# A change to a kernel

A Trainium2 kernel in raw Bass for eight cores. Each change is traced through the code before it is run; then its result is given, and at the end why.

## The inputs

From the reference program:

~~~python
kernel_name = 'mk_seq_postln_d1_jaxref_1024_e2a92d'
~~~

The reference program's inputs, by name, type and shape, before any split over the cores:

~~~text
L0_attn_x: float32 [1, 16384, 1024]
L0_attn_time_mix_k: float32 [1, 1, 1024]
L0_attn_time_mix_v: float32 [1, 1, 1024]
L0_attn_time_mix_r: float32 [1, 1, 1024]
L0_attn_time_decay: float32 [16, 64]
L0_attn_time_first: float32 [16, 64]
L0_attn_Wk: float32 [1024, 1024]
L0_attn_Wv: float32 [1024, 1024]
L0_attn_Wr: float32 [1024, 1024]
L0_attn_Wo: float32 [1024, 1024]
L0_attn_ln_g: float32 [1024]
L0_attn_ln_b: float32 [1024]
L0_ffn_gate_w: float32 [8, 1024]
L0_ffn_w_up: float32 [8, 2048, 1024]
L0_ffn_w_down: float32 [8, 1024, 2048]
L0_ffn_expert_bias: float32 [8]
~~~

## The kernel

This version passes the check below. Parts that the changes do not touch are left out, as marked.

~~~python
import contextlib
import numpy as np
import concourse.bass as bass
import concourse.mybir as mybir
from concourse.bass_utils import run_bass_kernel_spmd
F32 = mybir.dt.float32
BF16 = mybir.dt.bfloat16
I32 = mybir.dt.int32
U8 = mybir.dt.uint8
AF = mybir.ActivationFunctionType
ALU = mybir.AluOpType
AX = mybir.AxisListType
NCORES = 8
C = 1024
KC = 8
TC = 2048
WARM = 512
TT = 512
NT = 1 + TC // TT
# ... lines 20 to 46 left out
class Signal:
    def __init__(self, sem, known):
        self.sem = sem
# ... lines 50 to 52 left out
    def up(self, *event, step=1):
        self.n += step
        self.found[event] = self.n
        return self.sem, step
    def at(self, *event):
        return self.known[event] if self.known is not None else 1
def view(t, first, *dims, partitions=128):
# ... lines 60 to 70 stand in the diff
def build_once(known):
    nc = bass.Bass("TRN2", target_bir_lowering=False)
    xt_d = nc.dram_tensor("xt", [NT, 128, KC * (TT + 1)], F32, kind="ExternalInput").ap()
    xr_d = nc.dram_tensor("xr", [TC, C], F32, kind="ExternalInput").ap()
    wk_d = nc.dram_tensor("wk", [128, KC * C], F32, kind="ExternalInput").ap()
# ... lines 76 to 82 left out
    x1_d = nc.dram_tensor("x1", [TC, C], BF16, kind="Internal").ap()
    y_d = nc.dram_tensor("y", [NBLK * 128, C], BF16, kind="Internal").ap()
    st = contextlib.ExitStack()
    with st:
        def sb(name, shape, dt):
            return st.enter_context(nc.sbuf_tensor(name, shape, dt))
        W8 = sb("W8", [128, NSLOT * QE * 2], U8)
        XTN = KC * (TT + 1)
# ... lines 91 to 95 left out
        SMALL = sb("SMALL", [128, 96], F32)
# ... lines 97 to 111 left out
        RT = sb("RT", [128, 320], F32)
        EX = sb("EX", [128, 112], F32)
# ... lines 114 to 125 left out
        SL = 2 * QE
# ... lines 127 to 133 left out
        ZX = W8[:, 5 * SL:6 * SL].bitcast(F32).rearrange("p (j c) -> p j c", j=4)
        X1B = W8[:, 6 * SL:6 * SL + 8192].bitcast(BF16).rearrange("p (n c) -> p n c", n=4)
        GT = W8[:, 6 * SL + 8192:6 * SL + 12288].bitcast(F32).rearrange("p (k t) -> p k t", k=KC)
# ... lines 137 to 157 left out
        U = [st.enter_context(nc.psum_tensor(f"U{i}", [128, 1024], F32)) for i in range(4)]
        P = [U[i // 2][:, (i % 2) * 512:(i % 2) * 512 + 512] for i in range(8)]
        PB = [p.bitcast(BF16) for p in P]
        sg = {s: Signal(st.enter_context(nc.semaphore(s)), known and known[s]) for s in SIGNALS}
        sem = {s: st.enter_context(nc.semaphore(s)) for s in LOADS}
# ... lines 163 to 166 left out
        xrsem = [sem["d_xr0"], sem["d_xr1"], sem["d_xr2"], sem["d_xr3"]]
        def up(name, *event):
            return sg[name].up(*event)
        def at(name, *event):
            return sg[name].sem, sg[name].at(*event)
        def down_bank(n, half, b):
            return 5 + (4 * n + 2 * half + b) % 3
        V, S, T_, G, SY = nc.vector, nc.scalar, nc.tensor, nc.gpsimd, nc.sync
        blk = st.enter_context(nc.Block())
        LAST = NT - 1
        @blk.tensor
        def _(eng):
            def project(bank, w, x, mc):
                for kc in range(KC):
                    ins = T_.matmul(P[bank], w[:, kc, mc * 128:(mc + 1) * 128], x[:, kc, :],
                                    start=(kc == 0), stop=(kc == KC - 1))
                return ins
            def gate_round(t, m, bank):
                j, half = divmod(m, 2)
                eng.wait_ge(*at("a_x1", t, j))
                for i in range(4):
                    k = half * 4 + i
                    ins = T_.transpose(P[bank][:, i * 128:(i + 1) * 128],
# ... lines 190 to 196 stand in the diff
                for k in range(KC):
                    ins = T_.matmul(P[7][:, j * 8:(j + 1) * 8], GT[:, k, :],
                                    c("gate", k * 8, k * 8 + 8),
                                    start=(k == 0), stop=(k == KC - 1))
                ins.then_inc(*up("p_logit", t, j))
            def rank(t):
                eng.wait_ge(*at("v_pre", t))
                eng.wait_ge(*at("a_score", t))
                T_.matmul(P[7][:, 64:96], TRI, BOTH[:, :], start=True, stop=False)
                T_.matmul(P[7][:, 64:96], ONEB, PRE[:, :], start=False, stop=True
                          ).then_inc(*up("p_rank", t))
            def tokens(t):
                eng.wait_ge(*at("v_hot", t, "s"))
                for i in range(8):
                    ins = T_.matmul(P[1][:, 0:256], HIGH[:, i * 128:(i + 1) * 128], LOW[:, i, :],
                                    start=(i == 0), stop=(i == 7))
                ins.then_inc(*up("p_tok", t))
            def fold(mc):
                if mc == 0:
                    eng.wait_ge(sem["d_wo"], 16)
                    eng.wait_ge(*at("v_gb"))
                if mc < 4:
                    for kc in (2 * mc, 2 * mc + 1):
                        for n in range(2):
                            ins = T_.matmul(P[6 + n], GB[:, kc, :], WOS[:, kc, n * 512:(n + 1) * 512],
# ... lines 222 to 224 left out
                elif mc in (5, 6):
                    eng.wait_ge(*at("a_setup", "sums" if mc == 5 else "mean"))
                    for n in range(2):
                        ins = T_.matmul(P[6 + n], PICKG if mc == 5 else PICKB, SUMS[:, n * 512:(n + 1) * 512],
                                        start=True, stop=True)
                    ins.then_inc(*up("p_setup", "g" if mc == 5 else "b"))
            def attention(t):
                b = t % 2
                for mc in range(KC):
                    if mc == 0:
                        eng.wait_ge(sem["d_wk"], 16)
# ... lines 236 to 238 left out
                    if mc >= 2:
                        eng.wait_ge(*at("a_k", t, mc - 2))
                    elif t > 0:
                        eng.wait_ge(*at("a_k", t - 1, KC - 2 + mc))
# ... lines 243 to 245 left out
                    if mc == 0:
                        eng.wait_ge(sem["d_wv"], 16)
# ... lines 248 to 255 left out
                    if t > 0:
                        if mc == 0:
                            eng.wait_ge(sem["d_wr"], 16)
                            eng.wait_ge(*at("v_mixr", t, KC - 1))
                        if mc >= 2:
                            eng.wait_ge(*at("v_o", t, mc - 2))
                        if t > 1 and mc == 0:
                            eng.wait_ge(*at("v_z", t - 1, 3))
# ... lines 264 to 277 stand in the diff
                if t == 1:
                    eng.wait_ge(sem["d_cstb"], 16)
                for j in range(4):
                    for i, src in enumerate((O, OSQ)):
                        for kc in range(KC):
                            ins = T_.matmul(P[0][:, 2 * j + i:2 * j + i + 1],
# ... lines 284 to 286 left out
            def out_proj(t):
                if t == 1:
                    eng.wait_ge(*at("v_wo", KC - 1))
                for j in range(4):
                    if j >= 2:
                        eng.wait_ge(*at("v_z", t, j - 2))
                    for n in range(2):
                        for kc in range(KC):
                            ins = T_.matmul(P[2 + 2 * (j % 2) + n], O[:, kc, j * 128:(j + 1) * 128],
                                            WOT[:, kc, n * 512:(n + 1) * 512],
                                            start=(kc == 0), stop=(kc == KC - 1))
                    ins.then_inc(*up("p_wo", t, j))
# ... lines 299 to 307 stand in the diff
            rank(LAST - 1)
# ... lines 309 to 315 stand in the diff
                    eng.wait_ge(*at("v_st", LAST, "mean"))
                gate_round(LAST, m, bank)
                if m in (3, 5, 7):
                    logits(LAST, m // 2 - 1)
            logits(LAST, 3)
            tokens(LAST - 1)
            rank(LAST)
            T_.matmul(P[6][:, 0:8], ONEB, CUM[:, :], start=True, stop=True
                      ).then_inc(*up("p_count", 0))
            eng.wait_ge(*at("v_tok", LAST - 1))
            tokens(LAST)
            eng.wait_ge(*at("v_tab", "hot"))
            eng.wait_ge(*at("v_tab", "tok"))
            T_.matmul(P[0][:, 64:64 + NBLK], TOK[:, :], ONEHOT[:, :], start=True, stop=True
                      ).then_inc(*up("p_count", 2))
            T_.matmul(P[6][:, 16:16 + NBLK], c("erow"), ONEHOT[:, :], start=True, stop=True
# ... lines 332 to 344 left out
            def up_half(n, half):
# ... lines 346 to 348 left out
                for j in range(4 * half, 4 * half + 4):
# ... lines 350 to 353 left out
                    for hb in (2 * j, 2 * j + 1):
                        for k in range(KC):
                            ins = T_.matmul(P[j % 4][:, 256 * (hb % 2):256 * (hb % 2) + 256],
# ... lines 357 to 359 left out
            def down_half(n, half):
                w = weights(n, 2 + half).rearrange("p (k m) -> p k m", k=HC)
                for b in range(2):
                    if 4 * n + 2 * half + b >= 3:
                        eng.wait_ge(*at("v_yb", 4 * n + 2 * half + b - 3))
                    for k in range(HC):
                        ins = T_.matmul(P[down_bank(n, half, b)], HT[n % 2][:, k, b * 128:(b + 1) * 128],
# ... lines 367 to 383 left out
        def _(eng):
            def mix(t, kc, name, dst, tm):
# ... lines 386 to 389 left out
                V.scalar_tensor_tensor(dst[t % 2][:, kc, :], D[kc % 2], c(tm, kc, kc + 1),
                                       XT[:, kc, 0:TT], ALU.mult, ALU.add
                                       ).then_inc(*up(name, t, kc))
            def mixes(t, kc, which):
                if "k" in which:
                    mix(t, kc, "v_mixk", MK, "tmk")
                if "v" in which:
                    mix(t, kc, "v_mixv", MV, "tmv")
                if "r" in which and t > 0:
                    mix(t, kc, "v_mixr", MR, "tmr")
# ... lines 400 to 409 stand in the diff
                    eng.wait_ge(*at("v_state", t - 1, mc))
# ... lines 411 to 417 stand in the diff
                              ).then_inc(*up("v_state", t, mc))
# ... lines 419 to 425 stand in the diff
                        eng.wait_ge(*at("p_wo", t - 1, 3))
                    eng.wait_ge(*at("v_wkv", t, mc))
# ... lines 428 to 433 stand in the diff
                for kc in range(KC):
                    V.scalar_tensor_tensor(WOT[:, kc, :], WOS[:, kc, :], c("g", kc, kc + 1), MEANW,
                                           ALU.mult, ALU.subtract).then_inc(*up("v_wo", kc))
            MEAN, MSQ, VAR, STD, RSTD0 = [SMALL[:, 4 * i:4 * i + 4] for i in range(5)]
            def norm0(t):
                eng.wait_ge(*at("p_stat", t))
                V.tensor_scalar(MEAN, view(U[0], 0, [2, 4]), 1.0 / C, None, ALU.mult
                                ).then_inc(*up("v_st", t, "m"))
                V.tensor_scalar(VAR, view(U[0], 1, [2, 4]), 1.0 / C, LN_EPS, ALU.mult, ALU.add
# ... lines 443 to 447 left out
                eng.wait_ge(*at("a_root", t, "o"))
                V.reciprocal(RSTD0, STD).then_inc(*up("v_st", t, "r"))
                eng.wait_ge(*at("v_st", t, "r"))
            def zed(t, j):
                eng.wait_ge(*at("p_wo", t, j))
                eng.wait_ge(*at("g_x", t, j))
                V.scalar_tensor_tensor(ZX[:, j, :], U[1 + j % 2][:, :], RSTD0[:, j:j + 1], ZX[:, j, :],
                                       ALU.mult, ALU.add, accum_out=SMALL[:, 32 + j:33 + j]
                                       ).then_inc(*up("v_z", t, j))
            def norm1(t, j):
                s_, ss, mean, var, std, rstd, nmr, sq = [SMALL[:, 32 + 4 * i + j:33 + 4 * i + j]
# ... lines 459 to 461 left out
                eng.wait_ge(*at("a_sq", t, j))
                eng.wait_ge(*at("v_ln", t, j, "m"))
                V.tensor_tensor(sq, mean, mean, ALU.mult).then_inc(*up("v_ln", t, j, "sq"))
                V.tensor_scalar(var, ss, 1.0 / C, LN_EPS, ALU.mult, ALU.add
# ... lines 466 to 468 left out
            def norm1b(t, j):
                s_, ss, mean, var, std, rstd, nmr, sq = [SMALL[:, 32 + 4 * i + j:33 + 4 * i + j]
                                                         for i in range(8)]
                eng.wait_ge(*at("a_root", t, j))
# ... lines 473 to 476 left out
            SC = RT[:, 0:32]
            BI, EQ, PR, B2, DD, TM, TN = [RT[:, 32 * i:32 * i + 32] for i in range(1, 8)]
            M1, F1 = RT[:, 256:260], RT[:, 260:264]
            def by_e(a):
                return a.rearrange("p (j e) -> p j e", j=4)
            def spread(a, first, n=NE, j=4):
                return view(a, first, [1, j], [0, n])
            def top(t, src, dst, n):
                V.tensor_reduce(M1, by_e(src), AX.X, ALU.max).then_inc(*up("v_mask", t, n, "max"))
                eng.wait_ge(*at("v_mask", t, n, "max"))
                V.tensor_tensor(by_e(EQ), by_e(src), spread(RT, 256), ALU.is_equal
# ... lines 488 to 491 left out
                V.tensor_reduce(F1, by_e(PR), AX.X, ALU.max).then_inc(*up("v_mask", t, n, "first"))
                eng.wait_ge(*at("v_mask", t, n, "first"))
                V.tensor_tensor(by_e(dst), by_e(PR), spread(RT, 260), ALU.is_equal
                                ).then_inc(*up("v_mask", t, n, "one"))
                eng.wait_ge(*at("v_mask", t, n, "one"))
            def masks(t):
                q = (t - 1) * 32
                eng.wait_ge(*at("a_score", t))
                V.tensor_tensor(BI, SC, c("eb"), ALU.add).then_inc(*up("v_mask", t, "b"))
                eng.wait_ge(*at("v_mask", t, "b"))
                top(t, BI, MASK1[:, q:q + 32], 1)
                V.scalar_tensor_tensor(B2, MASK1[:, q:q + 32], NEG, BI, ALU.mult, ALU.add
                                       ).then_inc(*up("v_mask", t, "b2"))
                eng.wait_ge(*at("v_mask", t, "b2"))
                top(t, B2, MASK2[:, q:q + 32], 2)
                if t > 1:
                    eng.wait_ge(*at("p_rank", t - 1))
                V.tensor_tensor(BOTH[:, :], MASK1[:, q:q + 32], MASK2[:, q:q + 32], ALU.add
                                ).then_inc(*up("v_mask", t, "both"))
                V.tensor_copy(PRE[:, 0:8], CUM[:, :]).then_inc(*up("v_mask", t, "p0"))
                eng.wait_ge(*at("v_mask", t, "p0"))
                for j in range(1, 5):
                    dst = PRE[:, 8 * j:8 * j + 8] if j < 4 else CUM[:, :]
                    ins = V.tensor_tensor(dst, PRE[:, 8 * j - 8:8 * j], BOTH[:, 8 * j - 8:8 * j],
                                          ALU.add)
                    if j < 4:
                        ins.then_inc(*up("v_mask", t, "p", j))
# ... lines 519 to 530 stand in the diff
                V.tensor_tensor(DD, U[3][:, 512 + 64:512 + 96], c("ebase"), ALU.add
                                ).then_inc(*up("v_dst", t, "d"))
                eng.wait_ge(*at("v_dst", t, "d"))
                for i, (m, d, tmp) in enumerate(((MASK1, D1, TM), (MASK2, D2, TN))):
                    V.tensor_tensor(tmp, m[:, q:q + 32], DD, ALU.mult).then_inc(*up("v_dst", t, "m", i))
                    eng.wait_ge(*at("v_dst", t, "m", i))
                    V.tensor_reduce(d[:, 4 * t - 4:4 * t], by_e(tmp), AX.X, ALU.add
                                    ).then_inc(*up("v_dst", t, "s", i))
                for i, d in enumerate((D1, D2)):
                    eng.wait_ge(*at("v_dst", t, "s", i))
                    V.tensor_copy(LOI[:, 4 * i:4 * i + 4], d[:, 4 * t - 4:4 * t]
                                  ).then_inc(*up("v_dst", t, "i", i))
                eng.wait_ge(*at("v_dst", t, "i", 1))
                V.tensor_scalar(LOI[:, 8:16], LOI[:, 0:8], 127, None, ALU.bitwise_and
                                ).then_inc(*up("v_dst", t, "and"))
                eng.wait_ge(*at("v_dst", t, "and"))
                V.tensor_copy(HILO[:, 0:8], LOI[:, 8:16]).then_inc(*up("v_dst", t, "lo"))
                eng.wait_ge(*at("v_dst", t, "lo"))
                for i, d in enumerate((D1, D2)):
                    V.tensor_tensor(HILO[:, 8 + 4 * i:12 + 4 * i], d[:, 4 * t - 4:4 * t],
                                    HILO[:, 4 * i:4 * i + 4], ALU.subtract).then_inc(*up("v_dst", t, "hi", i))
                iota = view(CONST, CST["iota"][0], [0, 8], [1, 128])
                if t > 1:
                    eng.wait_ge(*at("p_tok", t - 1))
                V.tensor_tensor(LOW[:, :, 128:256], iota, view(HILO, 0, [1, 8], [0, 128]), ALU.is_equal
                                ).then_inc(*up("v_hot", t, "lo"))
                eng.wait_ge(*at("v_dst", t, "hi", 1))
                V.scalar_tensor_tensor(view(HIGH, 0, [128, 8], [1, 128]), iota, 128.0,
                                       view(HILO, 8, [1, 8], [0, 128]), ALU.mult, ALU.is_equal
                                       ).then_inc(*up("v_hot", t, "hi"))
                eng.wait_ge(*at("v_hot", t, "lo"))
                V.tensor_scalar(LOW[:, :, 0:128], LOW[:, :, 128:256], c("p"), None, ALU.mult
                                ).then_inc(*up("v_hot", t, "p"))
                eng.wait_ge(*at("v_hot", t, "p"))
                for i in range(2):
                    V.tensor_tensor(LOW[:, 4 * i:4 * i + 4, 128:256], LOW[:, 4 * i:4 * i + 4, 128:256],
                                    view(CONST, CST["sub"][0] + 4 * t - 4, [1, 4], [0, 128]), ALU.mult
                                    ).then_inc(*up("v_hot", t, "s") if i else up("v_hot", t, "s0"))
            def add_tokens(t):
                eng.wait_ge(*at("p_tok", t))
                if t == 1:
                    V.tensor_copy(TOKS[:, :], P[1][:, 0:256]).then_inc(*up("v_tok", t))
                else:
                    eng.wait_ge(*at("v_tok", t - 1))
                    V.tensor_tensor(TOKS[:, :], TOKS[:, :], P[1][:, 0:256], ALU.add
                                    ).then_inc(*up("v_tok", t))
            V.memset(ONES, 1.0).then_inc(*up("v_set", 0))
            V.memset(CUM[:, :], 0.0).then_inc(*up("v_set", 1))
            V.memset(EX[:, 16:17], float(NPAIR)).then_inc(*up("v_set", 2))
            eng.wait_ge(*at("v_set", 1))
            eng.wait_ge(sem["d_cst"], 16)
            for kc in range(KC):
                V.tensor_scalar(GB[:, kc, 0:64], ONES[:, 0:64], c("g", kc, kc + 1), None, ALU.mult
                                ).then_inc(*up("v_set", "g", kc))
                V.tensor_scalar(GB[:, kc, 64:128], ONES[:, 0:64], c("b", kc, kc + 1), None, ALU.mult
                                ).then_inc(*up("v_set", "b", kc))
            V.tensor_scalar(PICKG, ONES, c("ident", 0, 1), 1.0 / C, ALU.mult, ALU.mult
                            ).then_inc(*up("v_set", "pickg"))
            V.tensor_scalar(PICKB, ONES, c("ident", 64, 65), None, ALU.mult).then_inc(*up("v_gb"))
            for kc in range(KC):
                mixes(0, kc, "kv")
            eng.wait_ge(*at("a_dec"))
            for mc in range(KC):
                chain(0, mc)
            for t in range(1, NT):
                for mc in range(KC):
# ... lines 597 to 606 stand in the diff
                zed(t, 0)
                zed(t, 1)
                norm1(t, 0)
                zed(t, 2)
                norm1b(t, 0)
                norm1(t, 1)
                zed(t, 3)
# ... lines 614 to 625 stand in the diff
            places(LAST)
# ... lines 627 to 633 stand in the diff
            eng.wait_ge(*at("v_tab", "over"))
            V.tensor_reduce(ex(PAIRS), K8, AX.X, ALU.add).then_inc(*up("v_tab", "pairs"))
            eng.wait_ge(*at("v_tab", "pairs"))
            V.tensor_tensor(K9, view(EX, PAIRS, [0, 8], [1, 9]),
                            view(CONST, CST["lt"][0], [9, 8], [1, 9]), ALU.mult
                            ).then_inc(*up("v_tab", "lt"))
# ... lines 640 to 650 stand in the diff
            V.scalar_tensor_tensor(LEFT, ex(SEL, 1), -2.0, c("j"), ALU.mult, ALU.add
                                   ).then_inc(*up("v_tab", "left"))
            V.scalar_tensor_tensor(AT, ex(SEL + 1, 1), 2.0, c("j1"), ALU.mult, ALU.add
                                   ).then_inc(*up("v_tab", "at"))
            eng.wait_ge(*at("v_tab", "at"))
            V.scalar_tensor_tensor(PLACE, LEFT, 0.0, AT, ALU.is_lt, ALU.mult).then_inc(*up("v_tab", "place"))
            eng.wait_ge(*at("v_tab", "place"))
            V.tensor_scalar(ONEHOT[:, :], c("iota1"), PLACE, None, ALU.is_equal
                            ).then_inc(*up("v_tab", "hot"))
            add_tokens(LAST)
# ... lines 661 to 666 stand in the diff
            def pairs(first, a, b):
                return GROUP[:, first + a:first + b]
            FROM, SKIP, N = 0, NPAIR, NPAIR - 1
            V.tensor_copy(pairs(FROM, 0, NPAIR), view(U[3], 16, [2, NPAIR])).then_inc(*up("v_tab", "from"))
            eng.wait_ge(*at("v_tab", "from"))
            V.tensor_scalar(pairs(SKIP, 1, N), pairs(FROM, 1, N), 0.0, None, ALU.is_equal
                            ).then_inc(*up("v_tab", "empty"))
            V.tensor_tensor(RT[:, 1:SPLIT], pairs(FROM, 1, SPLIT), pairs(FROM, 0, SPLIT - 1), ALU.is_equal
                            ).then_inc(*up("v_tab", "again0"))
            V.tensor_tensor(RT[:, SPLIT:N], pairs(FROM, SPLIT, N), pairs(FROM, SPLIT + 1, NPAIR), ALU.is_equal
                            ).then_inc(*up("v_tab", "again1"))
            eng.wait_ge(*at("v_tab", "again1"))
            V.tensor_tensor(pairs(SKIP, 1, N), pairs(SKIP, 1, N), RT[:, 1:N], ALU.add).then_inc(*up("v_tab", "skip"))
            eng.wait_ge(*at("v_tab", "skip"))
            V.scalar_tensor_tensor(pairs(FROM, 1, N), pairs(SKIP, 1, N), 65536.0, pairs(FROM, 1, N),
                                   ALU.mult, ALU.add).then_inc(*up("v_tab", "row"))
            eng.wait_ge(*at("v_tab", "row"))
            V.tensor_tensor(WIDX[:, 16:16 * N].rearrange("p (n k) -> p n k", k=16),
                            view(GROUP, 1, [1, N - 1], [0, 16]),
                            view(CONST, CST["wrow"][0], [0, N - 1], [1, 16]), ALU.add
                            ).then_inc(*up("v_tab", "widx"))
            P8 = view(RT, 0, [8, NSUB], [1, 8])
            def tables():
                V.scalar_tensor_tensor(ex(BASE), ex(BEFORE), 256.0, c("e2k"), ALU.mult, ALU.subtract
                                       ).then_inc(*up("v_fin", "base"))
                eng.wait_ge(*at("v_fin", "base"))
            def positions(a, m, d, pi):
                V.tensor_tensor(P8, view(m, 0, [8, NSUB], [1, 8]), view(EX, BASE, [0, NSUB], [1, 8]), ALU.mult
                                ).then_inc(*up("v_fin", a, "x"))
                eng.wait_ge(*at("v_fin", a, "x"))
                V.tensor_reduce(RT[:, 128:128 + NSUB], P8, AX.X, ALU.add).then_inc(*up("v_fin", a, "base"))
                eng.wait_ge(*at("v_fin", a, "base"))
                V.tensor_tensor(pi[:, :], RT[:, 128:128 + NSUB], d[:, :], ALU.add
# ... lines 700 to 708 left out
            def rows_out(n, half, b):
# ... lines 710 to 713 left out
                V.tensor_copy(YB[blk % NYB][:, 512 * half:512 * half + 512], P[down_bank(n, half, b)]
# ... lines 715 to 733 left out
            eng.wait_ge(sem["d_x1in"], 32)
            def col(k, i):
                return LASTS[:, k * NSUB + i:k * NSUB + i + 1]
            def sum_a(i):
                eng.wait_ge(tsem[i], 32)
                V.scalar_tensor_tensor(OUT[:, i, :], YA[:, 2 * i, :], WW1[:, i:i + 1], X1L[i],
                                       ALU.mult, ALU.add).then_inc(*up("v_z1", i))
            def sum_b(i):
                eng.wait_ge(*at("v_z1", i))
                V.scalar_tensor_tensor(OUT[:, i, :], YA[:, 2 * i + 1, :], WW2[:, i:i + 1], OUT[:, i, :],
                                       ALU.mult, ALU.add, accum_out=col(0, i)
                                       ).then_inc(*up("v_z2", i))
            def moments(i):
                eng.wait_ge(*at("v_z2", i))
                V.tensor_scalar(col(2, i), col(0, i), 1.0 / C, None, ALU.mult
                                ).then_inc(*up("v_nm", i, "m"))
                eng.wait_ge(*at("v_nm", i, "m"))
                V.tensor_tensor(col(3, i), col(2, i), col(2, i), ALU.mult
                                ).then_inc(*up("v_nm", i, "sq"))
                eng.wait_ge(*at("a_ss", i))
                V.tensor_scalar(col(1, i), col(1, i), 1.0 / C, LN_EPS, ALU.mult, ALU.add
                                ).then_inc(*up("v_nm", i, "e"))
                eng.wait_ge(*at("v_nm", i, "e"))
                V.tensor_tensor(col(1, i), col(1, i), col(3, i), ALU.subtract
                                ).then_inc(*up("v_nm", i, "v"))
            def scales(i):
                eng.wait_ge(*at("a_sd", i))
                V.reciprocal(col(5, i), col(4, i)).then_inc(*up("v_nm", i, "r"))
                eng.wait_ge(*at("v_nm", i, "r"))
                V.scalar_tensor_tensor(col(3, i), col(2, i), -1.0, col(5, i), ALU.mult, ALU.mult
                                       ).then_inc(*up("v_nm", i, "n"))
# ... lines 765 to 774 left out
        def _(eng):
            STD = SMALL[:, 12:16]
            VAR = SMALL[:, 8:12]
            def k_copy(t, mc):
# ... lines 779 to 783 left out
                S.activation(KB[mc % 2], P[mc % 2], AF.Copy).then_inc(*up("a_k", t, mc))
            def o_square(t, mc):
# ... lines 786 to 788 left out
                S.activation(OSQ[:, mc, :], O[:, mc, :], AF.Square).then_inc(*up("a_osq", t, mc))
            def gate_copy(t, m, bank):
                half = m % 2
                eng.wait_ge(*at("p_round", t, m))
                if m >= 2:
                    eng.wait_ge(*at("p_logit", t, m // 2 - 1))
                elif t > 1:
                    eng.wait_ge(*at("p_logit", t - 1, 3))
                S.activation(GT[:, 4 * half:4 * half + 4, :].rearrange("p k t -> p (k t)"), P[bank],
                             AF.Copy).then_inc(*up("a_gt", t, m))
            def score(t):
                eng.wait_ge(*at("p_logit", t, 3))
                if t > 1:
                    eng.wait_ge(*at("v_mask", t - 1, "ww", 1))
                S.activation(RT[:, 0:32], U[3][:, 512:544], AF.Sigmoid).then_inc(*up("a_score", t))
            def small(k, j):
# ... lines 805 to 812 stand in the diff
                S.activation(small(4, j), small(3, j), AF.Sqrt).then_inc(*up("a_root", t, j))
# ... lines 814 to 821 stand in the diff
            S.activation(DEC[:, :], c("td"), AF.Exp).then_inc(*up("a_dec"))
            for mc in range(KC):
                k_copy(0, mc)
# ... lines 825 to 832 stand in the diff
                    if t == 1 and mc == 5:
                        eng.wait_ge(*at("p_setup", "g"))
                        S.activation(MEANW, U[3][:, :], AF.Copy).then_inc(*up("a_setup", "mean"))
# ... lines 836 to 848 stand in the diff
                square(t, 0)
                square(t, 1)
# ... lines 851 to 863 stand in the diff
                if j >= NRE:
                    eng.wait_ge(*at("v_h", n, j - NRE))
                elif n > 0:
                    eng.wait_ge(*at("v_h", n - 1, HC // 2 - NRE + j))
                S.activation(RE[j % NRE], P[j % 4], AF.Relu).then_inc(*up("a_relu", n, j))
            def rows_t(n, b):
# ... lines 870 to 873 left out
                S.activation(XTT[n % 2][:, :, b * 128:(b + 1) * 128],
# ... lines 875 to 886 left out
            for i in range(NSUB + 1):
                if i < NSUB:
                    eng.wait_ge(*at("v_z2", i))
                    S.activation(JUNK[:, 1024 * (i % 2):1024 * (i % 2) + 1024], OUT[:, i, :], AF.Square,
                                 accum_out=col(1, i)).then_inc(*up("a_ss", i))
                    eng.wait_ge(*at("v_nm", i, "v"))
                    S.activation(col(4, i), col(1, i), AF.Sqrt).then_inc(*up("a_sd", i))
                if i > 0:
                    eng.wait_ge(*at("v_nm", i - 1, "n"))
                    S.activation(OUT[:, i - 1, :], OUT[:, i - 1, :], AF.Identity, bias=col(3, i - 1),
                                 scale=col(5, i - 1)).then_inc(*up("a_out", i - 1))
        @blk.gpsimd
        def _(eng):
            def delta(t, kc):
                if kc == 0:
                    eng.wait_ge(sem["d_x"], 16 * (t + 1))
# ... lines 903 to 908 left out
                G.tensor_tensor(D[kc % 2], XT[:, kc, 1:TT + 1], XT[:, kc, 0:TT], ALU.subtract
                                ).then_inc(*up("g_d", t, kc))
            def residual(t, j):
                eng.wait_ge(xrsem[j], 16 * t)
# ... lines 913 to 918 stand in the diff
                            wx_d[row:row + 512, :].rearrange("(k p) c -> p k c", p=128)
                            ).then_inc(wsem[q], 16)
            def load(n, quarter):
                q = 4 * (n % 2) + quarter
                eng.wait_ge(*at(*(("p_up", n - 2, 3), ("p_up", n - 2, 7), ("p_dn", n - 2, 1, 0),
                       ("p_dn", n - 2, 1, 1))[quarter]))
                for k in range(4):
                    col = 16 * ORDER[n] + 4 * quarter + k
                    G.indirect_dma_start(SLOT[q][:, k * 2048:(k + 1) * 2048], None, wx_d,
# ... lines 928 to 930 left out
            def gather(n):
                for b in range(2):
# ... lines 933 to 936 left out
                    G.indirect_dma_start(XG[:, blk % RING, :], None, x1_d,
                                         bass.IndirectOffsetOnAxis(IDX[:, col:col + 1], 0)
                                         ).then_inc(gsem[blk % RING], 16)
            LAST_ROW = G.to_reg(NE * 16 * 128 - 1)
            G.dma_start(CONSTB[:, :], cstb_d).then_inc(sem["d_cstb"], 16)
            G.dma_start(WKT, wk_d.rearrange("p (k m) -> p k m", k=KC)).then_inc(sem["d_wk"], 16)
            G.dma_start(WVT, wv_d.rearrange("p (k m) -> p k m", k=KC)).then_inc(sem["d_wv"], 16)
            for kc in range(KC):
                delta(0, kc)
            G.dma_start(WRT, wr_d.rearrange("p (k m) -> p k m", k=KC)).then_inc(sem["d_wr"], 16)
            for kc in range(KC):
                delta(1, kc)
            for t in range(1, NT):
                for kc in range(KC):
                    if t + 1 < NT:
# ... lines 952 to 962 stand in the diff
            for n in range(2):
                gather(n)
            eng.wait_ge(*at("p_round", LAST, 7))
            preload(1, 1)
            eng.wait_ge(*at("p_tok", LAST))
            preload(1, 2)
            eng.wait_ge(*at("v_o", LAST, KC - 1))
# ... lines 970 to 985 left out
            G.dma_start(F8[:, 0:24576].bitcast(BF16).rearrange("p (n c) -> p n c", n=12),
                        x1_d[0:1536, :].rearrange("(n p) c -> p n c", p=128)).then_inc(sem["d_x1in"], 16)
            eng.wait_ge(*at("p_dn", NLIST - 2, 1, 1))
            G.dma_start(F8[:, 32768:40960].bitcast(BF16).rearrange("p (n c) -> p n c", n=4),
                        x1_d[1536:2048, :].rearrange("(n p) c -> p n c", p=128)).then_inc(sem["d_x1in"], 16)
# ... lines 991 to 994 left out
            for i in range(NSUB):
                for k, pi in enumerate((PI1, PI2)):
                    G.indirect_dma_start(YA[:, 2 * i + k, :], None, y_d,
# ... lines 998 to 1002 left out
        def _(eng):
            def x_load(t):
                SY.dma_start(XT, xt_d[t].rearrange("p (k t) -> p k t", k=KC)).then_inc(sem["d_x"], 16)
            SY.dma_start(CONST[:, :], cst_d).then_inc(sem["d_cst"], 16)
# ... lines 1007 to 1010 left out
            SY.dma_start(WOS, wo_d.rearrange("p (k m) -> p k m", k=KC)).then_inc(sem["d_wo"], 16)
# ... lines 1012 to 1014 left out
            x_load(2)
            for t in range(1, NT):
                for j in range(4):
                    if t == 1:
# ... lines 1019 to 1034 stand in the diff
                    eng.wait_ge(*at("v_yb", 4 * n + 2 + b))
                    SY.dma_start(y_d[place * 128:(place + 1) * 128, :], YB[blk % NYB]
                                 ).then_inc(ysem[blk % NYB], 16)
            for i in range(NSUB):
                eng.wait_ge(*at("a_out", i))
                SY.dma_start(out_d[i * 128:(i + 1) * 128, :], OUT[:, i, :]).then_inc(sem["d_out"], 16)
            eng.wait_ge(sem["d_out"], 16 * NSUB)
# ... lines 1042 to 1054 left out
def kernel(L0_attn_x, L0_attn_time_mix_k, L0_attn_time_mix_v, L0_attn_time_mix_r,
# ... lines 1056 to 1106 left out
    up = np.asarray(L0_ffn_w_up, np.float32).transpose(0, 2, 1)
# ... lines 1108 to 1118 left out
    for core in range(NCORES):
# ... lines 1120 to 1125 left out
        m["xt"] = np.stack([chunks(np.ascontiguousarray(xs[t * TT:t * TT + TT + 1].T))
# ... lines 1127 to 1133 left out
~~~

## The check

Each version is built for the chip and then run in the instruction-level simulator with its race detector on. The run must end, and the outputs must be finite and agree with the reference within bounds. A version can fail by a data race, a semaphore race, a deadlock, NaN or inf, wrong values, a read of memory that it has not written, or a refusal by the build. The simulator fills memory that was never written with NaN and refuses most reads of bytes that still belong to an earlier tile. The race detector takes semaphore waits and drains, with what follows from them, as order. Queue order serves between TensorE's matmuls and transposes, except in the row-tile case below; on another engine it does not order a compute instruction's write after an earlier compute instruction's read, whatever the distance. It also counts as data races, when nothing orders them, two engines on one PSUM bank and 32-partition quadrant, reads included; two matmuls from different row tiles of one tiling mode into one bank and quadrant; and two Pool instructions in which different Q7 cores both read or both write the same 16 partitions, the cores being counted from each operand's start partition. A wait on an engine's compute instruction covers its earlier compute instructions. Most reads of SBUF or PSUM bytes last written under another tensor's name are refused, padding included.

## Change 1, to the kernel above

~~~diff
--- before.py
+++ after.py
@@ -60,11 +60,11 @@
     return bass.AP(t, first, [[t.shape[1], partitions], *[list(d) for d in dims]])
 SIGNALS = ("p_k", "p_v", "p_r", "p_stat", "p_wo", "p_round", "p_logit", "p_rank", "p_setup", "p_count", "p_tok",
            "p_up", "p_dn", "p_xt",
-           "a_dec", "a_k", "a_osq", "a_cvec", "a_setup", "a_sq", "a_root", "a_x1b", "a_x1", "a_gt", "a_score",
+           "a_dec", "a_k", "a_osq", "a_cvec", "a_setup", "a_sq", "a_root", "a_x1", "a_gt", "a_score",
            "a_relu", "a_xt", "a_ss", "a_sd", "a_out",
            "v_tm", "v_mixk", "v_mixv", "v_mixr", "v_kv", "v_scan", "v_state", "v_wkv", "v_o",
            "v_gb", "v_wo", "v_st", "v_z", "v_ln", "v_mask", "v_pre", "v_dst", "v_hot", "v_tok", "v_tab", "v_fin", "v_h", "v_yb",
-           "v_z1", "v_z2", "v_nm", "v_set",
+           "v_z1", "v_z2", "v_gt", "v_nm", "v_set",
            "g_d", "g_x")
 LOADS = ("d_cst", "d_cstb", "d_wk", "d_wv", "d_wr", "d_wo", "d_x", "d_x1",
          "d_xr0", "d_xr1", "d_xr2", "d_xr3", "d_x1in", "d_out", "d_y")
@@ -190,7 +190,8 @@
                                        ZX[:, j, k * 128:(k + 1) * 128], IDF)
                 ins.then_inc(*up("p_round", t, m))
             def logits(t, j):
-                eng.wait_ge(*at("a_gt", t, 2 * j + 1))
+                eng.wait_ge(*at("a_gt", t, 2 * j))
+                eng.wait_ge(*at("v_gt" if t == LAST else "a_gt", t, 2 * j + 1))
                 if t > 1 and j == 0:
                     eng.wait_ge(*at("a_score", t - 1))
                     eng.wait_ge(*at("v_dst", t - 1, "d"))
@@ -264,14 +265,17 @@
                         project(4 + mc % 2, WRT, MR[b], mc).then_inc(*up("p_r", t, mc))
                     if t == 1:
                         fold(mc)
-                    if t > 1:
-                        if mc > 0:
-                            eng.wait_ge(*at("a_gt", t - 1, mc - 1))
-                        if mc in (2, 4, 6):
+                    if t > 1 and mc > 0:
+                        if mc > 1:
+                            eng.wait_ge(*at("a_gt", t - 1, mc - 2))
+                        if mc in (3, 5, 7):
                             logits(t - 1, mc // 2 - 1)
-                        gate_round(t - 1, mc, 6)
-                    if t > 2 and mc == 1:
+                        gate_round(t - 1, mc - 1, 6)
+                    if t > 2 and mc == 2:
                         rank(t - 2)
+                if t > 1:
+                    eng.wait_ge(*at("a_gt", t - 1, 6))
+                    gate_round(t - 1, 7, 6)
             def stats(t):
                 eng.wait_ge(*at("v_o", t, KC - 1))
                 eng.wait_ge(*at("a_osq", t, KC - 1))
@@ -299,9 +303,11 @@
             attention(0)
             for t in range(1, NT):
                 attention(t)
-                if t > 1:
+                if t == LAST:
                     logits(t - 1, 3)
                 stats(t)
+                if 1 < t < LAST:
+                    logits(t - 1, 3)
                 if t > 2:
                     tokens(t - 2)
                 out_proj(t)
@@ -309,7 +315,7 @@
             for m in range(8):
                 bank = (0, 2, 6)[m % 3]
                 if m >= 3:
-                    eng.wait_ge(*at("a_gt", LAST, m - 3))
+                    eng.wait_ge(*at("v_gt" if m % 2 == 0 else "a_gt", LAST, m - 3))
                 elif bank == 2:
                     eng.wait_ge(*at("v_z", LAST, 2))
                 elif bank == 0:
@@ -400,10 +406,11 @@
             def chain(t, mc):
                 i = mc % 2
                 nxt = t + 1 < NT
+                late = nxt and t > 0 and mc == KC - 1
                 eng.wait_ge(*at("p_v", t, mc))
                 eng.wait_ge(*at("a_k", t, mc))
                 V.tensor_tensor(KV[i], P[2 + i], KB[i], ALU.mult).then_inc(*up("v_kv", t, mc))
-                if nxt:
+                if nxt and not late:
                     mixes(t + 1, mc, "k")
                 eng.wait_ge(*at("v_kv", t, mc))
                 if t > 0:
@@ -411,7 +418,7 @@
                 V.tensor_tensor_scan(A[i], view(DEC, mc, [0, TT]), KV[i],
                                      STATE[:, mc:mc + 1] if t > 0 else 0.0, ALU.mult, ALU.add
                                      ).then_inc(*up("v_scan", t, mc))
-                if nxt:
+                if nxt and not late:
                     mixes(t + 1, mc, "v")
                 eng.wait_ge(*at("v_scan", t, mc))
                 V.tensor_copy(STATE[:, mc:mc + 1], A[i][:, TT - 1:TT]
@@ -419,7 +426,7 @@
                 if t > 0:
                     V.scalar_tensor_tensor(KV[i], KV[i], c("tf", mc, mc + 1), A[i], ALU.mult, ALU.add
                                            ).then_inc(*up("v_wkv", t, mc))
-                if nxt:
+                if nxt and not late:
                     mixes(t + 1, mc, "r")
                 if t > 0:
                     if t > 1 and mc == 0:
@@ -428,6 +435,8 @@
                     eng.wait_ge(*at("p_r", t, mc))
                     V.tensor_tensor(O[:, mc, :], P[4 + i], KV[i], ALU.mult
                                     ).then_inc(*up("v_o", t, mc))
+                if late:
+                    mixes(t + 1, mc, "kvr")
             def fold():
                 eng.wait_ge(*at("a_setup", "mean"))
                 eng.wait_ge(*at("p_setup", "b"))
@@ -519,12 +528,21 @@
                         eng.wait_ge(*at("v_mask", t, "p", j))
                     else:
                         ins.then_inc(*up("v_pre", t))
+                if t < LAST:
+                    weights_of(t)
+            def weights_of(t):
+                q = (t - 1) * 32
                 for i, (m, ww) in enumerate(((MASK1, WW1), (MASK2, WW2))):
                     V.tensor_tensor(TM, m[:, q:q + 32], SC, ALU.mult).then_inc(*up("v_mask", t, "w", i))
                     eng.wait_ge(*at("v_mask", t, "w", i))
                     V.tensor_reduce(ww[:, 4 * t - 4:4 * t], by_e(TM), AX.X, ALU.add
                                     ).then_inc(*up("v_mask", t, "ww", i))
                     eng.wait_ge(*at("v_mask", t, "ww", i))
+            def gate_half(m):
+                eng.wait_ge(*at("p_round", LAST, m))
+                eng.wait_ge(*at("p_logit", LAST if m > 1 else LAST - 1, m // 2 - 1 if m > 1 else 3))
+                V.tensor_copy(GT[:, 4:8, :].rearrange("p k t -> p (k t)"), P[(0, 2, 6)[m % 3]]
+                              ).then_inc(*up("v_gt", LAST, m))
             def places(t):
                 q = (t - 1) * 32
                 eng.wait_ge(*at("p_rank", t))
@@ -597,10 +615,10 @@
                     chain(t, mc)
                     if t == 1 and mc == 6:
                         fold()
-                    if mc == 1 and t > 2:
+                    if mc == 2 and t > 2:
                         places(t - 2)
                 norm0(t)
-                if t > 1:
+                if t == LAST:
                     masks(t - 1)
                 if t > 2:
                     add_tokens(t - 2)
@@ -614,12 +632,19 @@
                 norm1b(t, 1)
                 norm1(t, 2)
                 norm1b(t, 2)
+                if t == LAST:
+                    gate_half(1)
                 norm1(t, 3)
                 norm1b(t, 3)
+                if t == LAST:
+                    gate_half(3)
+                if 1 < t < LAST:
+                    masks(t - 1)
             places(LAST - 1)
+            for m in (5, 7):
+                gate_half(m)
             masks(LAST)
             add_tokens(LAST - 1)
-            eng.wait_ge(*at("v_pre", LAST))
             ROWS, PAIRS, BEFORE, BASE, SEL = 0, 8, 17, 25, 33
             def ex(first, n=8):
                 return EX[:, first:first + n]
@@ -627,7 +652,7 @@
             eng.wait_ge(*at("p_count", 0))
             V.tensor_copy(ex(ROWS), P[6][:, 0:8]).then_inc(*up("v_tab", "n"))
             eng.wait_ge(*at("v_tab", "n"))
-            K8, K9 = view(RT, 0, [8, 8], [1, 8]), view(RT, 0, [9, 8], [1, 9])
+            K8, K9 = view(RT, 32, [8, 8], [1, 8]), view(RT, 32, [9, 8], [1, 9])
             V.tensor_tensor(K8, view(EX, ROWS, [1, 8], [0, 8]),
                             view(CONST, CST["k256"][0], [8, 8], [1, 8]), ALU.is_gt
                             ).then_inc(*up("v_tab", "over"))
@@ -640,11 +665,11 @@
             eng.wait_ge(*at("v_tab", "lt"))
             V.tensor_reduce(ex(BEFORE), K9, AX.X, ALU.add).then_inc(*up("v_tab", "before"))
             eng.wait_ge(*at("v_tab", "before"))
-            V.tensor_tensor(view(RT, 80, [8, 2], [1, 8]), view(EX, PAIRS, [9, 2], [1, 8]),
+            V.tensor_tensor(view(RT, 104, [8, 2], [1, 8]), view(EX, PAIRS, [9, 2], [1, 8]),
                             view(CONST, CST["eq"][0], [0, 2], [1, 8]), ALU.mult
                             ).then_inc(*up("v_tab", "mine"))
             eng.wait_ge(*at("v_tab", "mine"))
-            V.tensor_reduce(ex(SEL, 2), view(RT, 80, [8, 2], [1, 8]), AX.X, ALU.add
+            V.tensor_reduce(ex(SEL, 2), view(RT, 104, [8, 2], [1, 8]), AX.X, ALU.add
                             ).then_inc(*up("v_tab", "sel"))
             AT, LEFT, PLACE = [ex(SEL + 2 + i, 1) for i in range(3)]
             eng.wait_ge(*at("v_tab", "sel"))
@@ -661,6 +686,7 @@
             eng.wait_ge(*at("v_tok", LAST))
             V.scalar_tensor_tensor(TOK[:, :], TOKS[:, 128:256], 128.0, TOKS[:, 0:128], ALU.mult, ALU.add
                                    ).then_inc(*up("v_tab", "tok"))
+            weights_of(LAST)
             eng.wait_ge(*at("p_count", 2))
             V.tensor_copy(IDX[:, :], P[0][:, 64:64 + NBLK]).then_inc(*up("v_tab", "idx"))
             eng.wait_ge(*at("p_count", 1))
@@ -805,8 +831,6 @@
                 return SMALL[:, 32 + 4 * k + j:33 + 4 * k + j]
             def square(t, j):
                 eng.wait_ge(*at("v_z", t, j))
-                if t > 1:
-                    eng.wait_ge(sem["d_x1"], 16 * 4 * (t - 1))
                 S.activation(X1B[:, j, :], ZX[:, j, :], AF.Square, accum_out=small(1, j)
                              ).then_inc(*up("a_sq", t, j))
                 eng.wait_ge(*at("v_ln", t, j, "v"))
@@ -814,8 +838,6 @@
             def normal(t, j):
                 eng.wait_ge(*at("v_ln", t, j, "n"))
                 eng.wait_ge(*at("a_sq", t, j))
-                S.activation(X1B[:, j, :], ZX[:, j, :], AF.Identity, bias=small(6, j), scale=small(5, j)
-                             ).then_inc(*up("a_x1b", t, j))
                 S.activation(ZX[:, j, :], ZX[:, j, :], AF.Identity, bias=small(6, j), scale=small(5, j)
                              ).then_inc(*up("a_x1", t, j))
             eng.wait_ge(sem["d_cst"], 16)
@@ -825,8 +847,8 @@
             for t in range(1, NT):
                 for mc in range(KC):
                     k_copy(t, mc)
-                    if t > 1 and mc > 0:
-                        gate_copy(t - 1, mc - 1, 6)
+                    if t > 1 and mc > 1:
+                        gate_copy(t - 1, mc - 2, 6)
                     if t == 1 and mc == 4:
                         eng.wait_ge(*at("p_setup", "sums"))
                         S.activation(SUMS, U[3][:, :], AF.Copy).then_inc(*up("a_setup", "sums"))
@@ -836,13 +858,17 @@
                     if mc > 0:
                         o_square(t, mc - 1)
                 if t > 1:
+                    gate_copy(t - 1, 6, 6)
+                if t == LAST:
                     gate_copy(t - 1, 7, 6)
                 o_square(t, KC - 1)
+                if 1 < t < LAST:
+                    gate_copy(t - 1, 7, 6)
                 if t == 1:
                     eng.wait_ge(*at("p_setup", "b"))
                     eng.wait_ge(*at("v_wo", KC - 1))
                     S.activation(CV, U[3][:, :], AF.Copy).then_inc(*up("a_cvec"))
-                if t > 1:
+                if t == LAST:
                     score(t - 1)
                 eng.wait_ge(*at("v_st", t, "var"))
                 S.activation(STD, VAR, AF.Sqrt).then_inc(*up("a_root", t, "o"))
@@ -851,13 +877,19 @@
                 normal(t, 0)
                 square(t, 2)
                 normal(t, 1)
+                if t == LAST:
+                    gate_copy(LAST, 0, 0)
                 square(t, 3)
                 normal(t, 2)
+                if t == LAST:
+                    gate_copy(LAST, 2, 6)
                 normal(t, 3)
-            for m in range(8):
-                gate_copy(LAST, m, (0, 2, 6)[m % 3])
-                if m == 4:
-                    S.activation(SMALL[:, 80:81], SMALL[:, 32:33], AF.Sigmoid)
+                if 1 < t < LAST:
+                    score(t - 1)
+                if t == LAST:
+                    gate_copy(LAST, 4, 2)
+            gate_copy(LAST, 6, 0)
+            S.activation(SMALL[:, 80:81], SMALL[:, 32:33], AF.Sigmoid)
             score(LAST)
             def relu(n, j):
                 eng.wait_ge(*at("p_up", n, j))
@@ -913,6 +945,10 @@
                 if t == 1 and j == 0:
                     eng.wait_ge(*at("a_cvec"))
                 G.tensor_tensor(ZX[:, j, :], ZX[:, j, :], CV, ALU.add).then_inc(*up("g_x", t, j))
+            def keep(t, j):
+                eng.wait_ge(*at("a_x1", t, j))
+                r = (t - 1) * TT + j * 128
+                G.dma_start(x1_d[r:r + 128, :], ZX[:, j, :]).then_inc(sem["d_x1"], 16)
             def preload(which, quarter):
                 q, row = 4 * which + quarter, 2048 * (7 * which) + 512 * quarter
                 G.dma_start(SLOT[q].rearrange("p (k c) -> p k c", k=4),
@@ -952,11 +988,17 @@
                         delta(t + 1, kc)
                 for j in range(4):
                     residual(t, j)
+                if t < LAST:
+                    for j in range(4):
+                        keep(t, j)
             eng.wait_ge(*at("p_r", LAST, KC - 1))
             for quarter in range(3):
                 preload(0, quarter)
+            for j in range(3):
+                keep(LAST, j)
             eng.wait_ge(*at("p_wo", LAST, 3))
             preload(0, 3)
+            keep(LAST, 3)
             preload(1, 0)
             eng.wait_ge(*at("v_tab", "idx"))
             eng.wait_ge(sem["d_x1"], 16 * 16)
@@ -1019,16 +1061,12 @@
                         eng.wait_ge(*at("v_wo", KC - 1))
                     else:
                         eng.wait_ge(*at("p_round", t - 1, 2 * j + 1))
+                        eng.wait_ge(sem["d_x1"], 16 * 4 * (t - 1))
                     r = (t - 1) * TT + j * 128
                     SY.dma_start(ZX[:, j, :], xr_d[r:r + 128, :]).then_inc(xrsem[j], 16)
                 if t + 2 < NT:
                     eng.wait_ge(*at("v_mixr", t + 1, KC - 1))
                     x_load(t + 2)
-                for j in range(4):
-                    eng.wait_ge(*at("a_x1b", t, j))
-                    r = (t - 1) * TT + j * 128
-                    SY.dma_start(x1_d[r:r + 128, :], X1B[:, j, :]
-                                 ).then_inc(sem["d_x1"], 16)
             for n in range(NLIST):
                 for b in range(2):
                     blk, place = FIRST[n] + b, 2 * ORDER[n] + b
~~~

### Trace

1. The hunks, in order.
   - Signal list: `a_x1b` goes, `v_gt` comes.
   - `logits`: waits on `a_gt` (t, 2j), and on `v_gt` for the odd half when t == LAST.
   - `attention`: gate rounds and logits move one mc later, the eighth round goes after the loop, and `rank(t - 2)` goes to mc 2 (banks 6 and 7).
   - PE main loop: `logits(t - 1, 3)` goes after `stats` for t = 2, 3.
   - Final gate loop: bank waits are split between `v_gt` and `a_gt`.
   - `chain`: the mixes of mc 7 go last.
   - `masks`: the weight sums become `weights_of`; `gate_half` is new on VectorE (GT[4:8], banks 2, 0, 6, 2).
   - Vector loop: `places(t - 2)` at mc 2, `masks(t - 1)` at the end for t = 2, 3, `gate_half(1)` and `(3)` inside t = LAST, 5 and 7 after `places(LAST - 1)`.
   - Tables: K8/K9 and the "mine" scratch move within RT; `weights_of(LAST)` comes late.
   - ACT: the `X1B` copy goes; gate copies and `score` are reordered, and only even m remain for LAST.
   - Pool: `keep` stores x1 from ZX. SP: that store goes, and a `d_x1` wait before the ZX reload comes.

2. Constants. NT = 1 + 2048/512 = 5, so LAST = 4, and t runs 1 to 4 in the layer loops.

3. x1 store. `G.dma_start(x1_d[r:r + 128, :], ZX[:, j, :])` goes from F32 to BF16. The Trainium skill's DMA page ties a cast during DMA to the GpSimd-issued software path, and this one is issued there. The reload of ZX waits for `16 * 4 * (t - 1)`: 64 at t = 2, which is all four stores of t = 1. Could stores of t = 2 fill that count? `keep(2, 0)` follows `residual(2, 3)` on Pool, which waits for xr loads that SP issues after the wait. At the end 4 × 4 stores give 256 = `16 * 16`, awaited before `preload(1, 1)` overwrites slot 5, where ZX lies. The count closes this.

4. Could `keep(t, j)` block Pool in a circle? It waits for `a_x1` (t, j), which needs the norms of t. Those need chain(t), whose mixes need delta(t + 1), issued earlier in the same Pool iteration. No circle.

5. X1B is now only square's scratch. `square(t, j)` waits for `v_z` (t, j), and the earlier square of that slot is behind `a_sq`/`a_root` waits taken by norm1. `preload(1, 2)` comes after `p_tok` LAST, which lies downstream of all squares. Closed.

6. Gate pipeline for t = 2, 3. At mc 1: round 0. At mc 2: wait `a_gt` 0, round 1. At mc 3: `logits(t - 1, 0)` needs `a_gt` 1; ACT issues `gate_copy(t - 1, 1)` at its mc 3 after `k_copy(t, 3)`, whose projection PE has already issued. At mc 7: logits 2, round 6; then wait `a_gt` 6, round 7. `logits(t - 1, 0)` also waits for `v_dst` (t - 2, "d") when t - 1 > 1. At t = 3 that is `places(1)`, run by VectorE after chain(3, 2), while PE has issued rank(1) at mc 2 and waits at mc 3. chain(3, 2) needs only projections already issued, so it proceeds. At t = 4 the same holds with `places(2)`.

7. Bank 7 for middle t. `score(t - 1)` reads it after `p_logit` (t - 1, 3). The next write is `rank(t - 1)` in attention(t + 1), which waits for `a_score`. Ordered. `masks(2)` waits for `p_rank` 1 from attention(3), and `masks(3)` for `p_rank` 2 from attention(4); both are already issued.

8. Late mixes. They run after `v_o` (t, 7), which needs only `p_r` (t, 7). SP's `x_load` still waits for `v_mixr` (t + 1, 7), now the last signal. Nothing circles.

9. The tail of t = LAST. PE after the loop: `rank(3)`, then rounds. m = 0 on bank 0, m = 1 on bank 2 after `v_z` (4, 2), m = 2 on bank 6, m = 3 on bank 0 after `a_gt` (4, 0). After m = 3 comes `logits(4, 0)`, since `m // 2 - 1` is 0. Its waits are `a_gt` (4, 0), `v_gt` (4, 1), then, because of `if t > 1 and j == 0`, `a_score` (3) and `eng.wait_ge(*at("v_dst", t - 1, "d"))`, that is `v_dst` (3, "d").

10. Who gives `v_dst` (3, "d")? Only `places(3)`. In the loop `places(t - 2)` runs for t = 3 and 4, giving 1 and 2. The call that gives 3 is `places(LAST - 1)`, after the loop on VectorE. Does VectorE get there? Before it, inside t = 4: `gate_half(1)`, `norm1(4, 3)`, `norm1b(4, 3)`, `gate_half(3)`.

11. `gate_half(1)`: waits for `p_round` (4, 1) and `p_logit` (3, 3). Both are reachable, as round 1 needs only `v_z` (4, 2) and `a_x1` (4, 0), so it completes. `norm1(4, 3)` needs `a_sq` (4, 3); ACT issues square 3 after `gate_copy(LAST, 0, 0)`, which waits for `p_round` (4, 0) and `p_logit` (3, 3). That completes too.

12. `gate_half(3)`: with m = 3 the second wait is `p_logit` at LAST, `3 // 2 - 1` = 0, so `p_logit` (4, 0). This increment is attached to the final matmul of `logits(4, 0)`. Is there an earlier increment that could meet it? `up` counts each event, and `p_logit` (4, 0) is the 13th after twelve from t = 1 to 3, so a wait for 13 needs this very matmul.

13. The circle: VectorE at `gate_half(3)` waits for `p_logit` (4, 0); PE at `logits(4, 0)` waits for `v_dst` (3, "d"); that stands in `places(3)`, behind `gate_half(3)` in VectorE's own stream. All lines are printed and no schedule escapes. ACT's `gate_copy(LAST, 2, 6)` hangs on the same `p_logit` (4, 0), so `a_x1` (4, 3) stays unset too.

14. Remaining places. `a_gt` for odd LAST events is asked for nowhere in the printed lines: m - 3 = 1, 3 go to `v_gt` at m = 4, 6, and 0, 2, 4 go to `a_gt`. The K9 scratch spans RT 32 to 104, and "mine" 104 to 120, clear of SC at 0 to 32, which `weights_of(LAST)` still reads. Copy shapes are 4 × 128 = 512 words against one bank. None gives an earlier fault.

15. Forecast: the run stops in the last chunk with VectorE, TensorE and ScalarE waiting for one another. This is certain on every schedule, so it ranks first; no race or wrong value was found ahead of it.

Verdict before the run: it deadlocks (chance of passing: 3 in 100).

### Result

The version deadlocked.

~~~text
DeadlockException: Deadlock detected!
simulate(): machine quiescent with 5 timeline(s) still parked — deadlock:
  Core 0: PE waits for DVE, DVE waits for PE.
  Core 0: PE is stuck at I-1955 (EventSemaphore, just before kernel.py:199): v_dst (Sem145) is 22 and must be >= 23. DVE I-8520 (TensorTensor, kernel.py:549) would add 1, but comes 3 instructions after I-8517, where DVE is stuck; 21 more instructions would add to it.
  Core 0: DVE is stuck at I-8517 (EventSemaphore, just before kernel.py:544): p_logit (Sem106) is 12 and must be >= 13. PE I-1963 (Matmult, kernel.py:199) would add 1, but comes 8 instructions after I-1955, where PE is stuck; 3 more instructions would add to it.
  Core 0: ACT is stuck at I-9950 (EventSemaphore, just before kernel.py:823): p_logit (Sem106) is 12 and must be >= 13. PE I-1963 (Matmult, kernel.py:199) would add 1, but comes 8 instructions after I-1955, where PE is stuck; 3 more instructions would add to it.
  Core 0: SP is stuck at I-11605 (EventSemaphore, just before kernel.py:1074): v_yb (Sem151) is 0 and must be >= 3. DVE I-8703 (TensorCopy, kernel.py:740) would add 1, but comes 186 instructions after I-8517, where DVE is stuck; 91 more instructions would add to it.
  Core 0: PL is stuck at I-10888 (EventSemaphore, just before kernel.py:951): a_x1 (Sem121) is 15 and must be >= 16. ACT I-9954 (Activation, kernel.py:841) would add 1, but comes 4 instructions after I-9950, where ACT is stuck.
~~~

## Trying a fix

Step 13's circle: PE I-1955 wants v_dst 23 from DVE I-8520 in places(3); DVE I-8517, gate_half(3), wants p_logit 13 from PE I-1963. ACT, SP and PL are parked behind it. gate_half(3) has to follow places(LAST - 1), as gate_half(5) and gate_half(7) already do.

~~~diff
--- before.py
+++ after.py
@@ -637,10 +637,8 @@
                 norm1(t, 3)
                 norm1b(t, 3)
-                if t == LAST:
-                    gate_half(3)
                 if 1 < t < LAST:
                     masks(t - 1)
             places(LAST - 1)
-            for m in (5, 7):
+            for m in (3, 5, 7):
                 gate_half(m)
             masks(LAST)
~~~

places(3) needs only p_rank (3) and p_tok (2), both issued by TensorE before logits(4, 0). Then p_logit (4, 0) frees gate_half(3) and gate_copy(4, 2), and the rounds alternate without a circle: bank 0 is rewritten at m = 6 only after v_gt (4, 3). The v_gt order 1, 3, 5, 7 stays. The risk is a race or wrong value in the tail, which the deadlock kept from running, or in left-out lines. Chance of passing: 84 in 100.

The patched version passed the check.

The pass confirms that the order breaks the circle and that no second fault lay behind it in the simulator; the patched version was not run on a chip. It is a cure. "has to follow `places(LAST - 1)`" is too strong: only the `DD` add in it must come first. "needs only" also leaves out its waits on VectorE's own signals. Given up is the chance to copy round 3 ahead of the rest of `places(3)`.

## Why change 1 failed

The rule comes from the code and the message: each stream takes its waits in program order, so a signal's giver must not stand behind a wait that needs that signal. The `v_dst` wait also stands in the passing kernel. There ScalarE copied all LAST rounds, so VectorE reached `places(LAST - 1)` without waiting for a LAST logit. By the code's semaphores a chip would hang likewise (not run).

The trace in hindsight. The forecast was right, by the right cause. Steps 9, 10, 12 and 13 decided it. The message also bears out step 13's unset `a_x1` (4, 3).

Step 5 is false in a detail: "`a_sq`/`a_root` waits taken by norm1". In the printed lines `norm1` waits for `a_sq`, and the `a_root` wait stands in `norm1b`; nothing rested on it. Step 8's "needs only `p_r` (t, 7)" leaves out the printed `v_wkv` (t, 7) wait, again without effect. Step 6's "chain(3, 2) needs only projections already issued" likewise leaves out the printed wait for `a_k` (3, 2), which ScalarE gives before its gate copy of that mc. Step 15 is false in counting ScalarE among engines "waiting for one another": the message has only PE and DVE in the circle, and neither is stuck on a ScalarE signal. The other numbers recount correctly, among them 256 = `16 * 16` and RT 32 to 104 and 104 to 120.

The first result showed only that the stop came before any other fault. The patched version also ran the later accesses, such as step 5's preload, and the check found nothing there.

To carry over. When work moves to another engine's stream, list what that stream still owes behind the new wait, and follow the awaited signal's producer back through its own waits, conditional ones such as `if t > 1 and j == 0` included.
